# A change to a kernel

A Trainium2 kernel in raw Bass. Each change is traced through the code before it is run; then its result is given, and at the end why.

## The inputs

From the reference program:

~~~python
kernel_name = 'mk_gnn_resnorm_d4_gnn_r16_e4ee1d'
~~~

The reference program's inputs, by name, type and shape:

~~~text
x: float32 [6250, 64]
src: int32 [200000]
dst: int32 [200000]
edge_attr_16: float32 [200000, 16]
edge_attr_8: float32 [200000, 8]
edge_weight: float32 [200000]
L0_gnn_W_rad1: float32 [8, 64]
L0_gnn_b_rad1: float32 [64]
L0_gnn_W_rad2: float32 [64, 64]
L0_gnn_b_rad2: float32 [64]
L0_gnn_W_sph1: float32 [16, 64]
L0_gnn_b_sph1: float32 [64]
L0_gnn_W_sph2: float32 [64, 64]
L0_gnn_b_sph2: float32 [64]
L0_gnn_Wq: float32 [64, 64]
L0_gnn_Wk: float32 [64, 64]
L0_gnn_Wv: float32 [64, 64]
L2_gnn_W1: float32 [32, 68]
L2_gnn_b1: float32 [32]
L2_gnn_W2: float32 [6, 32]
L2_gnn_b2: float32 [6]
L3_gnn_W1: float32 [64, 64]
L3_gnn_b1: float32 [64]
L3_gnn_W2: float32 [64, 64]
L3_gnn_b2: float32 [64]
~~~

## The kernel

This version passes the check below. Parts that the changes do not touch are left out, as marked.

~~~python
import concourse.bass as bass
from concourse import mybir
from contextlib import ExitStack, nullcontext
import numpy as np
F32, BF16, I32, I16, U8 = mybir.dt.float32, mybir.dt.bfloat16, mybir.dt.int32, mybir.dt.int16, mybir.dt.uint8
ALU, ACT, AX = mybir.AluOpType, mybir.ActivationFunctionType, mybir.AxisListType
N_NODES, D = 6250, 64
N_EDGES = 200000
NB = 50
NL = N_NODES // NB
TE = 125
NT = N_EDGES // TE
G = 8
NG = NT // G
# ... lines 15 to 51 left out
def front(nc, io, tbl, key_rows, block_rows, sorted_rows, zeros, zeroed, x, ident, ident16, iota1, w_qkv, qkv, q_parts,
          kv_parts, qkv_rows, node_sums):
    QUAD = 4
    with ExitStack() as ctx:
        sb = lambda name, shape, dt: ctx.enter_context(nc.sbuf_tensor(f"front_{name}", shape, dt))
        pb = lambda name, shape: ctx.enter_context(nc.psum_tensor(f"front_{name}", shape, F32))
# ... lines 58 to 76 left out
        with nc.Block() as blk:
# ... lines 78 to 128 left out
            def _(dve):
# ... lines 130 to 185 left out
                for h in two:
                    at = slice(h * half, (h + 1) * half)
# ... lines 188 to 190 left out
def sort_edges(nc, io, tbl, key_rows, block_rows, sorted_rows, zeros, zeroed, n_spilled, n_pairs):
    with ExitStack() as ctx:
        sb = lambda name, shape, dt: ctx.enter_context(nc.sbuf_tensor(f"sort_{name}", shape, dt))
        pb = lambda name, shape: ctx.enter_context(nc.psum_tensor(f"sort_{name}", shape, F32))
# ... lines 195 to 198 left out
        before = sb("before", [TE, 2, TE], BF16)
# ... lines 200 to 245 left out
        with nc.Block() as blk:
            @blk.sync
            def _(sp):
# ... lines 249 to 259 left out
                def loads(u, edges):
                    sp.dma_start(key_row[u][:], key_rows[edges].rearrange("(a n) -> a n", a=1)
                                 .to_broadcast([TE, G * TE])).then_inc(loaded[u], 16)
                    sp.dma_start(block_row[u][:], block_rows[edges].rearrange("(a n) -> a n", a=1)
                                 .to_broadcast([NB, G * TE])).then_inc(loaded[u], 16)
# ... lines 265 to 305 left out
            def _(act):
                fill_zeros(act, sorted_rows, zeros, zeroed, ZERO_EARLY, ZERO_BY_ACT)
                act.wait_ge(const_in, N_CONST)
                def group(n, first):
                    u = 1 if first == 1 else n[1]
                    n = n[0]
                    for j in range(G):
# ... lines 313 to 320 left out
                        act.activation(count[(j + 1) % 2][:], ps_c[0:NB, 0:NB], ACT.Copy).then_inc(snapped, 1)
# ... lines 322 to 375 left out
            def _(dve):
# ... lines 377 to 399 left out
                STEPS = 12
                def places(g, it, u, done):
                    at = STEPS * g + 2 if done else STEPS * g + 1
# ... lines 403 to 446 left out
                at = STEPS * NG
# ... lines 448 to 458 left out
def project(nc, tag, x, weights, out, ident, n_out):
    with ExitStack() as ctx:
        sb = lambda name, shape, dt: ctx.enter_context(nc.sbuf_tensor(f"{tag}_{name}", shape, dt))
        pb = lambda name, shape: ctx.enter_context(nc.psum_tensor(f"{tag}_{name}", shape, F32))
# ... lines 463 to 470 left out
        with nc.Block() as blk:
            @blk.scalar
            def _(act):
                act.sem_inc(turned, 2)
                act.sem_inc(product, 2)
                with act.Fori(0, NB // 2) as it:
                    for u in two:
                        act.wait_ge(turned, 2 * it + (u + 1))
                        act.activation(block[u][:], x[:, bass.ds(2 * it + u, 1), :].rearrange("p a d -> p (a d)"),
                                       ACT.Copy).then_inc(staged, 1)
                    for u in two:
                        act.wait_ge(turned, 2 * it + (u + 3))
                        act.wait_ge(product, 2 * it + (u + 1))
                        act.activation(block_t[u][:], ps_t[u][0:D, 0:NL], ACT.Copy).then_inc(turned_sb, 1)
# ... lines 485 to 513 left out
def build_graph(nc, sorted_rows, q_parts, kv_parts, iota1, ident16, node_sums, w_all, hot_rows, src_rows, counts,
                counts_t):
    QW, ONES, REST, SUM, KEPT = 2, 2, 4, 5, 6
    RING = 5
    with ExitStack() as ctx:
        sb = lambda name, shape, dt: ctx.enter_context(nc.sbuf_tensor(f"graph_{name}", shape, dt))
        pb = lambda name, shape, dt=F32: ctx.enter_context(nc.psum_tensor(f"graph_{name}", shape, dt))
# ... lines 521 to 544 left out
        looked, qws, products, alphas, msgs = (sem(n) for n in ("looked", "qws", "products", "alphas", "msgs"))
# ... lines 546 to 575 left out
        with nc.Block() as blk:
# ... lines 577 to 648 left out
            def _(act):
                def turn(x):
                    act.wait_ge(turned, x.n + 1)
                    if x.j == 0 and (x.it is not None or x.load >= 2):
                        act.wait_ge(looked, x.n - Q_LOAD)
                        act.wait_ge(stored_s[x.b], 16 * x.loads_before(1))
                    act.activation(hot_t[x.b][:, :, :, x.s, :].rearrange("p e t v d -> p e t (v d)"),
                                   ps_t[x.g % 2][:].rearrange("p e t v d -> p e t (v d)"),
                                   ACT.Copy).then_inc(turned_sb, 1)
                def keep_weights(x):
                    act.activation(w_all[:, x.rows(), x.src()], edges[x.b][:, :, :, W], ACT.Copy)
                def keep_ones(x):
                    if x.it is not None or x.g >= RING:
                        act.wait_ge(summed, x.n - (RING - 1))
                    act.activation(parts[x.g % RING][:, :, D:MW:MW - 1 - D].rearrange("p (t v) c -> p t v c", t=2),
                                   edges[x.b][:, :, x.s, W:W + 2], ACT.Copy).then_inc(ones_kept, 1)
                def keep_counts(x, v):
# ... lines 666 to 669 left out
                    act.activation(st_t[x.b][:, 2 * x.j + v, :, :], ps_c[v][:, 1], ACT.Copy).then_inc(counts_sb, 1)
# ... lines 671 to 684 left out
            def _(pe):
# ... lines 686 to 705 left out
                def look_up(x):
# ... lines 707 to 725 left out
                    last.then_inc(looked, 1)
# ... lines 727 to 755 left out
            def _(dve):
# ... lines 757 to 762 left out
                def one_hots(x):
# ... lines 764 to 769 left out
                    if x.j == 0:
                        dve.wait_ge(lanes_kept, x.load + 1 if x.it is None else
# ... lines 772 to 777 left out
                def q_times_w(x):
                    dve.wait_ge(looked, x.n + 1)
# ... lines 780 to 795 left out
                def message(x):
# ... lines 797 to 799 left out
                    dve.tensor_tensor(parts[x.g % RING][:, :, 0:D].rearrange("p b (a c) -> p b a c", c=8),
                                      ps_kv[x.g % 2][:, :, D:2 * D].rearrange("p b (a c) -> p b a c", c=8),
                                      alpha[:].rearrange("p (b a) -> p b a", b=4).unsqueeze(3)
                                      .to_broadcast([128, 4, 8, 8]), ALU.mult).then_inc(msgs, 1)
# ... lines 804 to 809 left out
                dve.tensor_copy(iota2[:], iota1[:].unsqueeze(2).to_broadcast([128, 128, 2])).then_inc(iota_made, 1)
                dve.wait_ge(iota_made, 1)
                def step(x, new):
# ... lines 813 to 815 left out
                    if new and x.j == 0 and old is not None:
# ... lines 817 to 819 left out
                    if (last := x.back(KEPT)) is not None and last.sp == QUADS - 1:
                        add_sums(last)
                    if old is not None and (new and x.j > 0 or not new and old.g < N_QUADS):
                        sum_heads(old)
                    if (now := x.back(QW)) is not None and (new or now.g < N_QUADS):
                        q_times_w(now)
                    if old is not None and (new or old.g < N_QUADS):
                        message(old)
                    if now is not None and (new or now.g < N_QUADS):
# ... lines 829 to 836 left out
def spill_messages(nc, io, sorted_rows, qkv_rows, y_rows, y_sb, n_spilled, ident):
    YW = D + 2
    with ExitStack() as ctx:
        sb = lambda name, shape, dt: ctx.enter_context(nc.sbuf_tensor(f"spill_{name}", shape, dt))
        pb = lambda name, shape, dt=F32: ctx.enter_context(nc.psum_tensor(f"spill_{name}", shape, dt))
        sem = ctx.enter_context(Semaphores(nc))
        edges = sb("edges", [TE, ROW], F32)
        before = sb("before", [TE, TE], F32)
# ... lines 845 to 848 left out
        same, earlier = sb("same", [TE, TE], F32), sb("earlier", [TE, TE], F32)
        seen, spare = sb("seen", [TE, 1], F32), sb("spare", [TE, 1], F32)
        qw, alpha = sb("qw", [TE, D], F32), sb("alpha", [TE, 8], F32)
        msg = sb("msg", [TE, YW], F32)
# ... lines 853 to 858 left out
        with nc.Block() as blk:
# ... lines 860 to 892 left out
            def _(pe):
                n = pe.value_load(n_spilled[0:1, 0:1], min_val=1, max_val=NT + 1)
                with pe.Fori(0, n) as t:
                    pe.wait_ge(loaded, 16 * t + 16)
                    nc.tensor.matmul(ps_id[0:TE, 0:TE], edges[:, DST:DST + 1].to_broadcast([TE, TE]),
                                     ident[0:TE, 0:TE], start=True, stop=True).then_inc(row_ids, 1)
                    pe.wait_ge(matched, t + 1)
                    nc.tensor.matmul(ps_sum[0:TE, 0:YW], same[:], msg[:], start=True, stop=True).then_inc(summed, 1)
            @blk.vector
            def _(dve):
                n = dve.value_load(n_spilled[0:1, 0:1], min_val=1, max_val=NT + 1)
                dve.wait_ge(const, 64)
                with dve.Fori(0, n) as t:
# ... lines 906 to 925 left out
                    dve.tensor_tensor(msg[:, 0:D].rearrange("p (a c) -> p a c", c=8),
                                      of_src[:, 2 * D:3 * D].rearrange("p (a c) -> p a c", c=8),
                                      alpha[:].unsqueeze(2).to_broadcast([TE, 8, 8]), ALU.mult)
                    dve.tensor_copy(msg[:, D + 1:YW], edges[:, ONE:ONE + 1])
                    link(dve.tensor_copy(msg[:, D:D + 1], edges[:, W:W + 1]))
# ... lines 931 to 955 left out
def layer_norm(nc, tag, x, add, scale, tmp, out=None, out_rows=None):
    with ExitStack() as ctx:
# ... lines 958 to 962 left out
        wide = lambda a: a[:].unsqueeze(2).to_broadcast([NL, NB, D])
        with nc.Block() as blk:
            @blk.vector
            def _(dve):
# ... lines 967 to 971 left out
                link(dve.scalar_tensor_tensor(x[:], add, scale, x[:], ALU.mult, ALU.add))
# ... lines 973 to 985 left out
            if out_rows is not None:
# ... lines 987 to 1003 left out
def wide(col):
    return col[:].unsqueeze(2).to_broadcast([NL, NB, D])
CHUNK = 10
N_CHUNKS = NB // CHUNK
BY_ACT = 8
LOADS = ((0, 20), (20, 50))
class Spilled:
    ZB = 3
    def __init__(self, nc, ctx, sem, tag, io, sorted_rows, rows, y_rows, n_pairs, ident, gather, scatter, factor,
# ... lines 1013 to 1018 left out
        self.before, self.lane_col = sb("before", [TE, TE], F32), sb("lane_col", [TE, 1], F32)
        self.zeros = sb("zeros", [TE, YB // self.ZB * D if start_rows is None else D], F32)
        self.from_at, self.to = sb("from_at", [TE, 2], I32), sb("to", [TE, 2], I32)
        self.of_node = sb("of_node", [TE, 2, D], F32)
        self.same, self.earlier = sb("same", [TE, 2, TE], F32), sb("earlier", [TE, 2, TE], F32)
        self.seen, self.spare = sb("seen", [TE, 2], F32), sb("spare", [TE, 2], F32)
        self.msg, self.total = sb("msg", [TE, 2, D], F32), sb("total", [TE, 2, D], F32)
        self.ps = ctx.enter_context(nc.psum_tensor(f"{tag}_ps_spill", [128, 512], F32))
# ... lines 1027 to 1038 left out
    def clear(self, pool, first):
        if first:
            pool.memset(self.zeros[:], 0.0).then_inc(self.cleared, 1)
            pool.wait_ge(self.cleared, 1)
        pool.dma_start(self.y_rows.rearrange("(p z b) c -> p z (b c)", z=self.ZB, b=YB // self.ZB),
                       self.zeros[:].unsqueeze(1).to_broadcast([TE, self.ZB, YB // self.ZB * D])).then_inc(self.zeroed, 16)
# ... lines 1045 to 1055 left out
    def on_pool(self, pool, k, n, y_sb):
        pool.wait_ge(self.table, 32 * k + 32)
        pool.wait_ge(self.zeroed, 16 * k + (16 if self.start_rows is None else 48))
# ... lines 1059 to 1081 left out
    def on_tensor(self, pe, k, n):
        nc = self.nc
        with pe.Fori(0, n) as t:
            m = k * n + t
            pe.wait_ge(self.got, m * 16 + 16)
            for i in range(2):
                last = nc.tensor.matmul(self.ps[0:TE, i * TE:(i + 1) * TE],
                                        self.edges[:, i, self.scatter:self.scatter + 1].to_broadcast([TE, TE]),
# ... lines 1090 to 1092 left out
            for i in range(2):
                last = nc.tensor.matmul(self.ps[0:TE, 256 + i * D:256 + (i + 1) * D], self.same[:, i, :],
                                        self.msg[:, i, :], start=True, stop=True, skip_group_check=True)
            last.then_inc(self.summed, 1)
    def on_vector(self, dve, k, n):
        STEPS = 6
        with dve.Fori(0, n) as t:
# ... lines 1100 to 1108 left out
            link(dve.tensor_tensor(self.same[:], self.ps[0:TE, 0:2 * TE].rearrange("p (i e) -> p i e", i=2),
                                   self.edges[:, :, self.scatter:self.scatter + 1].to_broadcast([TE, 2, TE]), ALU.is_equal))
            link(dve.tensor_tensor(self.earlier[:], self.same[:], self.before[:].unsqueeze(1).to_broadcast([TE, 2, TE]),
                                   ALU.mult))
            link(dve.tensor_reduce(self.seen[:], self.earlier[:], AX.X, ALU.max))
            link(dve.scalar_tensor_tensor(self.spare[:], self.lane_col[:].to_broadcast([TE, 2]), float(N_NODES), ids,
# ... lines 1115 to 1118 left out
            link(dve.tensor_tensor(self.msg[:], self.of_node[:],
                                   self.edges[:, :, self.factor:self.factor + 1].to_broadcast([TE, 2, D]), ALU.mult))
            dve.sem_inc(self.matched, 1)
            dve.wait_ge(self.summed, m + 1)
            dve.tensor_copy(self.total[:].rearrange("p i d -> p (i d)"), self.ps[0:TE, 256:256 + 2 * D])\
# ... lines 1124 to 1126 left out
def pair_rows(p):
    return slice(2 * p, 2 * p + 2) if isinstance(p, int) else bass.ds(2 * p, 2)
def one_row(a, p, u):
    if len(a.shape) == 2:
        return a[:, 2 * p + u:2 * p + u + 1] if isinstance(p, int) else a[:, bass.ds(2 * p + u, 1)]
    return a[:, 2 * p + u, :] if isinstance(p, int) else \
        a[:, bass.ds(2 * p + u, 1), :].rearrange("p a d -> p (a d)")
class Beside:
# ... lines 1135 to 1140 left out
    def end(self):
        for _ in self.steps:
            pass
def spread(nc, tag, n_passes, matrix, gather, scatter, io, sorted_rows, rows, y_rows, n_pairs,
           ident, ident16, xs, parts, sums, y_sb, before_vector, post, n_steps, own_edges):
    PAIRS = NB // 2
    HR = NB // 2
    DVE_S = 13
    SPILL_AT, LATE, TWICE = 2, 6, 20
    assert TWICE - LATE + 2 * (PAIRS - TWICE) == PAIRS - 1
    EARLY = NB - 2
    with ExitStack() as ctx:
        sb = lambda name, shape, dt: ctx.enter_context(nc.sbuf_tensor(f"{tag}_{name}", shape, dt))
        pb = lambda name, shape, dt=F32: ctx.enter_context(nc.psum_tensor(f"{tag}_{name}", shape, dt))
# ... lines 1155 to 1158 left out
        ps = [pb(f"ps{u}", [128, 512]) for u in two]
# ... lines 1160 to 1162 left out
        first, step, posted, taken = sem("first"), sem("step"), sem("posted"), sem("row_taken")
        number = lambda k, p, u: k * NB + u + 2 * p
        at_start = lambda k, p: k == 0 and isinstance(p, int) and p == 0
        with nc.Block() as blk:
            @blk.sync
            def _(sp):
# ... lines 1169 to 1173 left out
                def pair(k, p):
                    for u in two:
                        for h in two:
                            if not at_start(k, p):
                                for by in (cast_a, cast_v):
                                    sp.wait_ge(by, 2 * number(k, p, u) + (h + 1 - 4))
                                    sp.sem_inc(taken, 1)
                            load(slice(2 * p + u, 2 * p + u + 1) if isinstance(p, int) else bass.ds(2 * p + u, 1), u, h)
                for k in range(n_passes):
                    pair(k, 0)
                    with sp.Fori(1, PAIRS) as p:
# ... lines 1185 to 1195 left out
            def _(act):
                def pair(k, p):
                    for u in two:
                        if not at_start(k, p):
                            act.wait_ge(row_done, number(k, p, u) - 1)
                        for h in two:
                            act.wait_ge(loaded[u][h], k * 16 * PAIRS + 16 * p + 16)
                            act.activation(cast[u][h][:, DVE_S:HR, :], mat[u][h][:, DVE_S:HR, :], ACT.Copy)\
                               .then_inc(cast_a, 1)
                for k in range(n_passes):
                    pair(k, 0)
                    act.wait_ge(posted, PAIRS * (k + 1))
                    spilled.write_table(act, xs)
                    with act.Fori(1, PAIRS) as p:
                        pair(k, p)
            @blk.tensor
            def _(pe):
                n = spilled.count(pe)
                def blocks(k, p, u, begin, end):
                    for b in range(begin, end):
                        if b in (0, HR):
                            for by in (cast_a, cast_v):
                                pe.wait_ge(by, 2 * number(k, p, u) + (b // HR + 1))
                        if isinstance(p, int) and p == 0 and u == 0 and b % 10 == 0:
                            pe.wait_ge(posted, PAIRS * k + min(b + 10, EARLY) // 2)
                        last = nc.tensor.matmul(ps[u][:, 0:3 * D], cast[u][b // HR][0:NL, b % HR, :],
# ... lines 1222 to 1224 left out
                def own(k, p, u):
                    row = parts[k % 2][:, 2 * p + u] if isinstance(p, int) else \
                        parts[k % 2][:, bass.ds(2 * p + u, 1)].rearrange("p a i d -> p (a i) d")
                    return nc.tensor.matmul(ps[u][:, 0:3 * D], ident16[0:NL, :], row.rearrange("p i d -> p (i d)"),
                                            start=False, stop=True)
                def pair(k, p):
                    for u in two:
                        if not at_start(k, p):
                            pe.wait_ge(row_kept, number(k, p, u) - 1)
# ... lines 1234 to 1237 left out
                def first_pair(k):
                    for u in two:
                        if k > 0:
                            pe.wait_ge(row_kept, number(k, 0, u) - 1)
                        blocks(k, 0, u, 0, EARLY)
                    pe.wait_ge(posted, PAIRS * k + PAIRS)
# ... lines 1244 to 1248 left out
                for k in range(n_passes):
                    first_pair(k)
                    with pe.Fori(1, SPILL_AT + 1) as p:
                        pair(k, p)
                    spilled.on_tensor(pe, k, n)
                    with pe.Fori(SPILL_AT + 1, PAIRS) as p:
                        pair(k, p)
            @blk.vector
            def _(dve):
                n = spilled.count(dve)
                dve.wait_ge(spilled.const, 32)
                before_vector(dve, Chain(dve, first, 0, 0))
                dve.sem_inc(posted, PAIRS)
                def steps(k, p):
                    at = PAIRS * sum(n_steps(j) for j in range(k)) + n_steps(k) * p
                    i = [0]
                    def link(ins):
                        i[0] += 1
                        ins.then_inc(step, 1)
                        dve.wait_ge(step, at + i[0])
                    dve.wait_ge(row_kept, number(k, p, 1) + 1)
# ... lines 1270 to 1272 left out
                def cast_half(k, p, u, h):
                    dve.wait_ge(loaded[u][h], k * 16 * PAIRS + 16 * p + 16)
                    dve.tensor_copy(cast[u][h][:, 0:DVE_S, :], mat[u][h][:, 0:DVE_S, :]).then_inc(cast_v, 1)
                def pair(k, p, by_row, at_once, ahead):
                    for u in two:
                        dve.wait_ge(row_done, number(k, p, u) + 1)
                        dve.tensor_reduce(one_row(sums, p, u), ps[u][0:NL, 0:3 * D].rearrange("p (i d) -> p d i", i=3),
                                          AX.X, ALU.add).then_inc(row_kept, 1)
                        for h in two:
                            if not isinstance(p, int) or p < PAIRS - 1:
                                cast_half(k, p + 1, u, h)
                            elif k < n_passes - 1:
                                cast_half(k + 1, 0, u, h)
                            by_row[u].go(at_once)
                        if by_row[0] is not by_row[1]:
                            by_row[u].end()
                    by_row[1].end()
                    ahead.end()
# ... lines 1291 to 1294 left out
                for k in range(n_passes):
                    for p in range(LATE):
                        if p == 0 and k > 0:
                            Beside(steps(k - 1, PAIRS - 1)).end()
                        pair(k, p, (none, none), 0, none)
                        if p == SPILL_AT:
# ... lines 1301 to 1305 left out
                    for p in range(TWICE, PAIRS):
                        a = TWICE - LATE + 2 * (p - TWICE)
                        pair(k, p, (Beside(steps(k, a)), Beside(steps(k, a + 1))), 4, none)
                Beside(steps(n_passes - 1, PAIRS - 1)).end()
def smooth(nc, io, sorted_rows, rows, y_rows, n_pairs, ident, ident16, x, out, dinv, xs, parts, y_sb, w_all, hot_rows,
           src_rows, x_rows, start_rows):
    PASSES = 3
# ... lines 1313 to 1315 left out
    PAIRS = NB // 2
    RING = 5
    ADD = 3
    SPILL_AT, LATE, TWICE = 1, 4, 22
    assert TWICE - LATE + 2 * (PAIRS - TWICE) == PAIRS - 1
    with ExitStack() as ctx:
        sb = lambda name, shape, dt: ctx.enter_context(nc.sbuf_tensor(f"smooth_{name}", shape, dt))
        pb = lambda name, shape, dt=F32: ctx.enter_context(nc.psum_tensor(f"smooth_{name}", shape, dt))
# ... lines 1324 to 1327 left out
        w_rows = [sb(f"w_rows{u}", [128, NB], F32) for u in two]
        msg = [sb(f"msg{c}", [128, CHUNK, D], F32) for c in range(RING)]
        rest = [sb(f"rest{c}", [128, CHUNK, D], F32) for c in range(RING)]
        last_part = [sb(f"last_part{c}", [128, CHUNK, D], BF16) for c in range(RING)]
# ... lines 1332 to 1336 left out
            sb(n, [NL, NB], F32) for n in ("less_by_scale", "of_norm", "less_square", "less_scale"))
        ps_a = [pb(f"ps_a{u}", [128, 512]) for u in two]
        ps_v = [pb(f"ps_v{u}", [128, 512]) for u in two]
        ps_s = [pb(f"ps_s{u}", [128, 512]) for u in two]
        spilled = Spilled(nc, ctx, sem, "smooth", io, sorted_rows, rows, y_rows, n_pairs, ident, SRC, DST, W, start_rows)
        hot_in = [[sem(f"hot_in{u}{i}") for i in two] for u in two]
        src_in = [[sem(f"src_in{u}{i}") for i in two] for u in two]
        looked_a, looked_v, scaled_a, scaled_v, w_kept, firsts, rests = (
            sem(n) for n in ("looked_a", "looked_v", "scaled_a", "scaled_v", "w_kept", "firsts", "rests"))
        chunk_done, sums_kept = sem("chunk_done"), sem("sums_kept")
# ... lines 1347 to 1352 stand in the diff
        with nc.Block() as blk:
            @blk.sync
            def _(sp):
                spilled.load_consts(sp)
                def load(row, u, i):
                    a, b = LOADS[i]
                    sp.dma_start(src[u][i][:].rearrange("p s d -> p (s d)"),
                                 src_rows[row, :, a:b, :].rearrange("a p s d -> (a p) (s d)")).then_inc(src_in[u][i], 16)
                    sp.dma_start(hot[u][i][:].rearrange("p s d v -> p (s d v)"),
                                 hot_rows[row, :, a:b, :].rearrange("a p s d -> (a p) (s d)")).then_inc(hot_in[u][i], 16)
                def rows_from(p, k):
                    for u in two:
                        for i in two:
                            sp.wait_ge(chunk_done, 2 * N_CHUNKS * p + (N_CHUNKS * (k * NB + u - 2) + LOADS[i][1] // CHUNK))
# ... lines 1367 to 1371 left out
                for k in range(PASSES):
                    with sp.Fori(1 if k == 0 else 0, PAIRS) as p:
                        rows_from(p, k)
            @blk.gpsimd
            def _(pool):
                n = spilled.count(pool)
                spilled.begin(pool, y_sb, start_made)
                for k in range(PASSES):
                    spilled.on_pool(pool, k, n, y_sb)
                    pool.wait_ge(spilled.y_in, 16 * k + 16)
                    if k < PASSES - 1:
                        spilled.begin_again(pool)
            @blk.scalar
            def _(act):
                def chunk(k, p, u, c):
                    g = 5 * u + c
                    row = row_of(k, p, u)
                    number = 2 * N_CHUNKS * p + (k * NB * N_CHUNKS + g)
                    at = msg[c]
                    if not (k == 0 and isinstance(p, int) and u == 0):
                        act.wait_ge(chunk_done, number - (RING - 1))
                    act.wait_ge(looked_a, number + 1)
# ... lines 1394 to 1399 stand in the diff
                    to_row = out[:, bass.ds(2 * p + u, 1), :].rearrange("p a d -> p (a d)") if not isinstance(p, int) \
                        else out[:, 2 * p + u, :]
                    act.activation(to_row, ps_s[u][0:NL, 0:D], ACT.Copy).then_inc(sums_kept, 1)
                def root(k, p):
                    act.wait_ge(normed, k * PAIRS + p + 1)
                    act.activation(norm[:], norm[:], ACT.Sqrt).then_inc(rooted, 1)
                def keep_weights(k, p, u):
# ... lines 1407 to 1413 stand in the diff
                def pair(k, p, roots):
                    is_first = k == 0 and isinstance(p, int) and p == 0
                    for u in two:
                        act.wait_ge(w_kept, row_of(k, p, u) + 1)
                        for c in range(N_CHUNKS):
                            chunk(k, p, u, c)
                            if c == 1 and u == 0 and not is_first:
                                keep_weights(k, p, 1)
                                act.wait_ge(w_kept, row_of(k, p, 1) + 1)
                            if c == 1 and u == 1:
                                if not isinstance(p, int) or p < PAIRS - 1:
                                    keep_weights(k, p + 1, 0)
                                elif k < PASSES - 1:
# ... lines 1427 to 1429 left out
                            if c == ADD - 1 and u == 0 and not is_first:
                                if isinstance(p, int) and p == 0:
                                    keep_sums(k - 1, PAIRS - 1, 1)
# ... lines 1433 to 1436 left out
                        if isinstance(p, int) and p == 0 and u == 0:
                            act.wait_ge(posted, PAIRS * (k + 1))
                            spilled.write_table(act, xs if k == 0 else x)
                    if k == PASSES - 1 and isinstance(p, int) and p == 1:
                        act.wait_ge(spilled.table, 32 * PASSES)
# ... lines 1442 to 1445 left out
                for k in range(PASSES):
                    pair(k, 0, {(0, ADD - 1): (k - 1, PAIRS - 1)} if k > 0 else {})
# ... lines 1448 to 1451 left out
                    for p in range(TWICE, PAIRS):
                        a = TWICE - LATE + 2 * (p - TWICE)
                        pair(k, p, {(0, 2): (k, a), (1, 2): (k, a + 1)})
                keep_sums(PASSES - 1, PAIRS - 1, 1)
                root(PASSES - 1, PAIRS - 1)
            @blk.tensor
            def _(pe):
                n = spilled.count(pe)
                def look_up(k, p, u, c):
                    g = N_CHUNKS * u + c
                    row = row_of(k, p, u)
                    number = N_CHUNKS * row + c
                    if isinstance(p, int) and p == 0 and u == 0:
# ... lines 1465 to 1474 stand in the diff
                                last = nc.tensor.matmul(ps[g % 2][:, (i - first) * D:(i - first + 1) * D],
                                                        src[u][t][0:NL, at, :], parts[k % 2][:, c * CHUNK + i, j, :],
                                                        start=j == 0, stop=j == 2, skip_group_check=True)
                        last.then_inc(looked, 1)
                def add_up(k, p, u, c):
                    row = row_of(k, p, u)
                    number = N_CHUNKS * row + c
                    if c * CHUNK in (LOADS[0][0], LOADS[1][0]):
                        pe.wait_ge(hot_in[u][part_of(c * CHUNK)[0]], 16 * PAIRS * k + 16 * p + 16)
                    pe.wait_ge(rests, number + 1)
                    if c == 0 and not (isinstance(row, int) and row < 2):
                        pe.wait_ge(sums_kept, row - 1)
                    if c == 0:
                        for j in range(3):
                            own = parts[k % 2][:, row - k * NB, j, :] if isinstance(row, int) else \
                                parts[k % 2][:, bass.ds(u + 2 * p, 1), j, :].rearrange("p a d -> p (a d)")
                            nc.tensor.matmul(ps_s[u][:, 0:D], ident16[0:NL, :], own, start=j == 0, stop=False)
                    for i in range(CHUNK):
                        t, at = part_of(c * CHUNK + i)
                        for j, part in enumerate((high(msg[c]), high(rest[c]), last_part[c][:])):
                            last = nc.tensor.matmul(ps_s[u][:, 0:D], hot[u][t][:, at // 2, :, at % 2], part[:, i, :],
                                                    start=False,
                                                    stop=c == N_CHUNKS - 1 and i == CHUNK - 1 and j == 2)
                    last.then_inc(chunk_done, 1)
                def pair(k, p):
                    for u in two:
                        for c in range(N_CHUNKS):
# ... lines 1502 to 1504 left out
                            elif u == 1:
                                add_up(k, p, 0, c - ADD + N_CHUNKS)
                            elif not isinstance(p, int) or p > 0:
                                add_up(k, p - 1, 1, c - ADD + N_CHUNKS)
                            elif k > 0:
                                add_up(k - 1, PAIRS - 1, 1, c - ADD + N_CHUNKS)
                for k in range(PASSES):
                    for p in range(LATE):
                        pair(k, p)
                        if p == SPILL_AT:
                            spilled.on_tensor(pe, k, n)
                    with pe.Fori(LATE, PAIRS) as p:
                        pair(k, p)
                for c in range(N_CHUNKS - ADD, N_CHUNKS):
                    add_up(PASSES - 1, PAIRS - 1, 1, c)
            @blk.vector
            def _(dve):
                n = spilled.count(dve)
                dve.wait_ge(spilled.const, 32)
                link = Chain(dve, first, 0, 0)
# ... lines 1525 to 1529 left out
                dve.sem_inc(posted, PAIRS)
# ... lines 1531 to 1535 left out
                def post(k, p):
                    b = pair_rows(p)
                    row = lambda a, u: a[:, bass.ds(2 * p + u, 1)] if not isinstance(p, int) else                         a[:, 2 * p + u:2 * p + u + 1]
                    row_x = lambda a, u: row(a, u).rearrange("p a d -> p (a d)")
                    is_last = k == PASSES - 1
                    at = STEPS * PAIRS * k + (LAST_STEPS if is_last else STEPS) * p
                    i = [0]
                    def link(ins):
                        i[0] += 1
                        ins.then_inc(step, 1)
                        dve.wait_ge(step, at + i[0])
# ... lines 1547 to 1554 left out
                    dve.wait_ge(rooted, k * PAIRS + p + 1)
# ... lines 1556 to 1569 left out
                        assert i[0] == LAST_STEPS
                        return
                    to_part = lambda j: parts[(k + 1) % 2][:, b, j, :]
                    link(dve.tensor_copy(to_part(0), x[:, b, :]))
                    yield
                    link(dve.tensor_tensor(left[:], x[:, b, :], to_part(0), ALU.subtract))
                    yield
                    link(dve.tensor_copy(to_part(1), left[:]))
                    yield
                    link(dve.tensor_tensor(to_part(2), left[:], to_part(1), ALU.subtract))
                    assert i[0] == STEPS
# ... lines 1581 to 1589 stand in the diff
                    dve.tensor_tensor(msg[c][:, BY_ACT:CHUNK, :],
                                      ps_v[(u * N_CHUNKS + c) % 2][:, 0:(CHUNK - BY_ACT) * D].rearrange("p (s d) -> p s d", d=D),
                                      w_rows[u][:, c * CHUNK + BY_ACT:(c + 1) * CHUNK].unsqueeze(2)
                                      .to_broadcast([128, CHUNK - BY_ACT, D]), ALU.mult).then_inc(scaled_v, 1)
                def pair(k, p, by_row, at_once, let_go, ahead):
                    for u in two:
                        beside = by_row[u]
                        for c in range(N_CHUNKS):
                            number = N_CHUNKS * row_of(k, p, u) + c
# ... lines 1599 to 1613 stand in the diff
                               .then_inc(rests, 1)
                            beside.go(at_once)
                            if c == 0 and u == 0:
                                ahead.end()
# ... lines 1618 to 1624 stand in the diff
                    for p in range(1, LATE):
# ... lines 1626 to 1632 stand in the diff
                    if k == PASSES - 1:
                        dve.wait_ge(x_in, 32)
                    with dve.Fori(LATE, TWICE) as p:
                        beside = Beside(post(k, p - LATE))
                        pair(k, p, (beside, beside), 1, ((1, 0),), none)
                    for p in range(TWICE, PAIRS):
                        a = TWICE - LATE + 2 * (p - TWICE)
                        pair(k, p, (Beside(post(k, a)), Beside(post(k, a + 1))), 2, ((0, 3), (1, 3)), none)
                Beside(post(PASSES - 1, PAIRS - 1)).end()
def coefficients(nc, io, x, tmp, coeff):
    P, HD2 = 6, 32
    M = N_NODES * D
    with ExitStack() as ctx:
        sb = lambda name, shape, dt=F32: ctx.enter_context(nc.sbuf_tensor(f"coeff_{name}", shape, dt))
        pb = lambda name, shape: ctx.enter_context(nc.psum_tensor(f"coeff_{name}", shape, F32))
# ... lines 1648 to 1653 left out
        ps_f, ps_m, ps_v, ps_h = (pb(n, [128, 512]) for n in ("ps_f", "ps_m", "ps_v", "ps_h"))
        ps_c = pb("ps_c", [128, 512])
        loaded, step, product, acted, cleared = (sem(n) for n in ("loaded", "step", "product", "acted", "cleared"))
        with nc.Block() as blk:
            @blk.sync
            def _(sp):
                for dst, src in ((w1, io["L2_gnn_W1"]), (w1t, io["L2_gnn_W1_t"][0:D, :]), (w2t, io["L2_gnn_W2_t"]),
                                 (b1, io["L2_gnn_b1"].rearrange("(p a) -> p a", a=1)),
                                 (b2, io["L2_gnn_b2"].rearrange("(a n) -> a n", a=1).to_broadcast([NL, P]))):
# ... lines 1663 to 1667 left out
            def _(pe):
# ... lines 1669 to 1674 left out
                nc.tensor.matmul(ps_v[0:NL, 0:1], ones[:], sq[:], start=True, stop=True).then_inc(product, 1)
# ... lines 1676 to 1678 left out
                nc.tensor.matmul(ps_c[0:NL, 0:P], h[:].to_broadcast([HD2, NL]), w2t[:], start=True, stop=True)\
# ... lines 1680 to 1687 left out
            def _(dve):
# ... lines 1689 to 1701 left out
                link(dve.tensor_scalar(stats[:, 1:2], ps_v[0:HD2, 0:1], 1.0 / (M - 1), None, ALU.mult))
# ... lines 1703 to 1718 left out
def polynomial(nc, shared, ident16, x, result, dis, coeff, xs, parts, sums, y_sb, rest, counts_t):
    PASSES = 5
    with ExitStack() as ctx:
# ... lines 1722 to 1724 left out
        twice, by_coeff = sb("twice", [NL, NB], F32), sb("by_coeff", [NL, PASSES, NB], F32)
        both = (parts, parts2)
        def before_vector(dve, link):
            dve.tensor_tensor(twice[:], dis[:], dis[:], ALU.mult)
            for k in range(PASSES):
# ... lines 1730 to 1733 left out
        def post(dve, link, k, p):
# ... lines 1735 to 1742 left out
            if k == PASSES - 1:
                return
            link(dve.tensor_tensor(xs[:, b, :], z[:], twice[:, b].unsqueeze(2).to_broadcast([NL, 2, D]), ALU.mult))
# ... lines 1746 to 1755 left out
        spread(nc, "poly", PASSES, counts_t, DST, SRC, *shared, ident16, xs, both, sums, y_sb, before_vector, post,
               lambda k: 2 if k == PASSES - 1 else 7, False)
def convolve(nc, tag, shared, ident16, h, out, bias, relu, dinv, xs, parts, sums, y_sb, rest, counts):
    with ExitStack() as ctx:
# ... lines 1760 to 1763 left out
        def post(dve, link, k, p):
# ... lines 1765 to 1767 left out
            link(dve.tensor_tensor(z[:], z[:], dinv[:, b].unsqueeze(2).to_broadcast([NL, 2, D]), ALU.mult))
            yield
            link(dve.tensor_tensor(z[:] if relu else out[:, b, :], z[:],
                                   bias[:].unsqueeze(1).to_broadcast([NL, 2, D]), ALU.add))
# ... lines 1772 to 1777 left out
def load_layer3(nc, io, w, bias):
    with ExitStack() as ctx:
        loaded = ctx.enter_context(Semaphores(nc))("w3_loaded")
        with nc.Block() as blk:
            @blk.sync
            def _(sp):
                for i in range(2):
                    sp.dma_start(w[i][:], io[f"L3_gnn_W{i + 1}"]).then_inc(loaded, 16)
                    sp.dma_start(bias[i][:], io[f"L3_gnn_b{i + 1}"].rearrange("(a n) -> a n", a=1)
                                 .to_broadcast([NL, D])).then_inc(loaded, 16)
# ... lines 1788 to 1830 left out
        both = sb("sums_rest", [NL, 2, NB, D], F32)
# ... lines 1832 to 1882 left out
~~~

## The check

Each version is built for the chip and then run in the instruction-level simulator with its race detector on. The run must end, and the outputs must be finite and agree with the reference within bounds. A version can fail by a data race, a semaphore race, a deadlock, NaN or inf, wrong values, a read of memory that it has not written, or a refusal by the build. The simulator fills memory that was never written with NaN and refuses most reads of bytes that still belong to an earlier tile.

## Change 1, to the kernel above

~~~diff
--- before.py
+++ after.py
@@ -1347,6 +1347,7 @@
         step, normed, rooted, posted, taken = (sem(n) for n in ("step", "normed", "rooted", "posted", "taken"))
         first, start_made, x_kept, x_in = sem("first"), sem("start_made"), sem("x_kept"), sem("x_in")
         row_of = lambda k, p, u: k * NB + u + 2 * p
+        by_dve = lambda k, p, g: N_CHUNKS * p + (N_CHUNKS * k * PAIRS + (g + 1) // 2)
         part_of = lambda b: (0, b) if b < LOADS[0][1] else (1, b - LOADS[1][0])
         STEPS, LAST_STEPS = 12, 8
         high = lambda a: a[:].bitcast(BF16)[:, :, 1::2]
@@ -1394,6 +1395,11 @@
                     for i in range(BY_ACT):
                         last = act.activation(at[:, i, :], ps_a[g % 2][:, i * D:(i + 1) * D], ACT.Copy,
                                               scale=w_rows[u][:, c * CHUNK + i:c * CHUNK + i + 1])
+                    if g % 2 == 0:
+                        act.wait_ge(looked_v, number + 1)
+                        for i in range(BY_ACT, CHUNK):
+                            last = act.activation(at[:, i, :], ps_v[0][:, (i - BY_ACT) * D:(i - BY_ACT + 1) * D], ACT.Copy,
+                                                  scale=w_rows[u][:, c * CHUNK + i:c * CHUNK + i + 1])
                     last.then_inc(scaled_a, 1)
                 def keep_sums(k, p, u):
                     act.wait_ge(chunk_done, N_CHUNKS * row_of(k, p, u) + N_CHUNKS)
@@ -1407,7 +1413,7 @@
                     if not (k == 0 and isinstance(p, int) and p == 0):
                         done = N_CHUNKS * (row_of(k, p, u) - 1 - u) if u == 0 else N_CHUNKS * row_of(k, p, 0)
                         act.wait_ge(scaled_a, done)
-                        act.wait_ge(scaled_v, done)
+                        act.wait_ge(scaled_v, by_dve(k, p, -6 if u == 0 else -1))
                     w_row = w_all[:, 2 * p + u, :] if isinstance(p, int) else \
                         w_all[:, bass.ds(2 * p + u, 1), :].rearrange("p a s -> p (a s)")
                     act.activation(w_rows[u][:], w_row, ACT.Copy).then_inc(w_kept, 1)
@@ -1465,10 +1471,12 @@
                         pe.wait_ge(posted, k * PAIRS + (c + 1) * CHUNK // 2)
                     if c * CHUNK in (LOADS[0][0], LOADS[1][0]):
                         pe.wait_ge(src_in[u][part_of(c * CHUNK)[0]], 16 * PAIRS * k + 16 * p + 16)
-                    for ps, first, end, scaled, looked in ((ps_a, 0, BY_ACT, scaled_a, looked_a),
-                                                           (ps_v, BY_ACT, CHUNK, scaled_v, looked_v)):
+                    for ps, first, end, looked in ((ps_a, 0, BY_ACT, looked_a), (ps_v, BY_ACT, CHUNK, looked_v)):
                         if not (isinstance(number, int) and number < 2):
-                            pe.wait_ge(scaled, number - 1)
+                            if ps is ps_a:
+                                pe.wait_ge(scaled_a, number - 1)
+                            elif g % 2 == 1:
+                                pe.wait_ge(scaled_v, by_dve(k, p, g - 2))
                         for i in range(first, end):
                             t, at = part_of(c * CHUNK + i)
                             for j in range(3):
@@ -1581,9 +1589,11 @@
                     dve.sem_inc(posted, 1)
                     yield
                 def scale(k, p, u, c):
+                    if (N_CHUNKS * u + c) % 2 == 0:
+                        return
                     number = N_CHUNKS * row_of(k, p, u) + c
                     dve.wait_ge(looked_v, number + 1)
-                    if c == 0:
+                    if c < 2:
                         dve.wait_ge(w_kept, row_of(k, p, u) + 1)
                     if not (isinstance(number, int) and number < RING):
                         dve.wait_ge(chunk_done, number - (RING - 1))
@@ -1599,15 +1609,11 @@
                             if (u, c) in let_go:
                                 beside.held = False
                             dve.wait_ge(scaled_a, number + 1)
-                            dve.wait_ge(scaled_v, number + 1)
+                            if (N_CHUNKS * u + c) % 2 == 1:
+                                dve.wait_ge(scaled_v, by_dve(k, p, N_CHUNKS * u + c))
                             dve.tensor_tensor(rest[c][:], msg[c][:], high(msg[c]), ALU.subtract).then_inc(firsts, 1)
                             if c + 1 < N_CHUNKS or u == 0:
                                 scale(k, p, u + (c + 1) // N_CHUNKS, (c + 1) % N_CHUNKS)
-                            elif not isinstance(p, int) or p < PAIRS - 1:
-                                if not (isinstance(p, int) and p == SPILL_AT):
-                                    scale(k, p + 1, 0, 0)
-                            elif k < PASSES - 1:
-                                scale(k + 1, 0, 0, 0)
                             beside.go(at_once)
                             dve.wait_ge(firsts, number + 1)
                             dve.tensor_tensor(last_part[c][:], rest[c][:], high(rest[c]), ALU.subtract)\
@@ -1618,7 +1624,6 @@
                         if by_row[0] is not by_row[1]:
                             beside.end()
                     by_row[1].end()
-                scale(0, 0, 0, 0)
                 for k in range(PASSES):
                     none = Beside(iter(()))
                     pair(k, 0, (none, none), 0, (), Beside(post(k - 1, PAIRS - 1)) if k > 0 else none)
@@ -1626,7 +1631,6 @@
                         pair(k, p, (none, none), 0, (), none)
                         if p == SPILL_AT:
                             spilled.on_vector(dve, k, n)
-                            scale(k, p + 1, 0, 0)
                     dve.wait_ge(spilled.y_in, 16 * k + 16)
                     if k == 0:
                         dve.wait_ge(x_kept, 32)
~~~

### Trace

1. Hunks in order.
   - `by_dve` is a new counting helper.
   - ACT `chunk`: for even g it also waits `looked_v` and scales slots 8 and 9 from `ps_v[0]` into `msg[c]`. `scaled_a` is then incremented by the slot 9 operation.
   - `keep_weights`: the `scaled_v` threshold changes.
   - PE `look_up`: the wait for `ps_v` changes, with none of its own for even g.
   - DVE `scale`: returns on even g, and waits `w_kept` when `c < 2`.
   - DVE `pair`: waits `scaled_v` only on odd g and drops the scale of the next pair's chunk 0.
   - The seed `scale(0, 0, 0, 0)` and the scale after the spill are removed.

2. Parity. `number = 250k + 10p + g` with g = 5u + c, so number and g share parity. DVE reads `ps_v[(u * N_CHUNKS + c) % 2]`, which is now always bank tensor 1. ACT reads `ps_v[0]`, and PE writes `ps_v[g % 2]`. The three agree.

3. Which chunks does DVE still scale? `scale` is called after `rest` for g+1, with g = 0..8 in each pair. At (u,c) = (0,0) it gives g=1, at (0,2) g=3, at (0,4) u=1,c=0 so g=5, at (1,1) g=7, at (1,3) g=9. That is five increments of `scaled_v` per pair and 125 per pass. Every removed call had u=0, c=0 and therefore g=0, which ACT now covers. No chunk is missed and none is scaled twice.

4. `by_dve = 5p + 125k + (g+1)//2`. For g=1 it gives 1, for g=9 it gives 5. For g=-1 it gives 5p+125k, all earlier pairs. For g=-6, Python's (-5)//2 is -3, so p=1, k=0 gives 2: g=1 and g=3 of pair 0, exactly the DVE users of `w_rows[0]`. A middle trip p=10 gives 47 = 45+2. Across a pass, (1,0,-6) gives 122 = 24·5+2. `keep_weights` for u=1 waits 5p, which covers g=5, 7, 9 of the previous pair. The ACT readers of `w_rows`, slots 8 and 9 included, are covered by the unchanged `scaled_a` threshold.

5. Can PE overwrite `ps_v[0]` while ACT still reads it? For even g the branch `elif g % 2 == 1` puts no wait before the `ps_v` matmuls. The `ps_a` turn of the same `look_up` runs first and does `pe.wait_ge(scaled_a, number - 1)`, which means chunk number-2 is finished. That increment now sits on the slot 9 read of `ps_v[0]`. The Trainium skill gives ScalarE a strict FIFO, and the earlier slots precede it there. For number = 12 the wait is 11, so chunk 10 is done. Closed by the `ps_a` wait.

6. Odd g: g=1 of pair p waits `by_dve(k, p, -1)` = 5p+125k, so g=9 of the previous pair has been read. g=3 waits one more, g=1 itself. Number 1 needs none. ACT on bank 0 and DVE on bank 1 touch different PSUM tensors of 2 KiB each, so there is no bank conflict.

7. Are slots 8 and 9 of `msg[c]` free when ACT writes them? The previous content belongs to chunk number-5, of odd parity, written by DVE and read by DVE `rest` and PE `add_up`. ACT waits `chunk_done >= number - 4`, so PE has finished number-5, which itself waited `rests`. The wait is skipped for k=0, integer p, u=0, which can include p=1 as printed. There `looked_a >= number + 1` remains: PE runs `look_up(8)` and then `add_up(5)` before `look_up(10)`, and the Trainium skill states that matmuls start and complete in program order. So number 10 is ordered after `add_up(5)`. In the other direction, an odd chunk on DVE overwrites ACT's slots behind its own `chunk_done` wait.

8. Removing `scale` on even chunks also removes DVE's `chunk_done` wait, which protected `rest[c]` and `last_part[c]` from being rewritten under PE reads. For number = 6, DVE waits `scaled_a >= 7`; ACT issued that chunk after `chunk_done >= 2`, so chunk 1 is consumed. For number = 10 the chain is `add_up(5)`, `looked_a` 11, `scaled_a` 11, then the `rest` write. Both orderings pass through semaphores.

9. Data for `rest`: an even chunk needs slots 0..9 from ACT, and `scaled_a >= number + 1` now counts the slot 9 write. An odd chunk waits `scaled_a` and `scaled_v >= by_dve(k,p,g)`, its own increment. Weights: the first odd chunk is c=1 for u=0 and c=0 for u=1, so `c < 2` reaches both. ACT already waits `w_kept` at the head of each u.

10. Deadlock at the start: PE looks up chunk 0 with no scale wait, both `looked_a` and `looked_v` reach 1, ACT scales ten slots, DVE makes `rest` 0 and then scales chunk 1 once `looked_v` is 2. In steady state ACT's added wait on `looked_v` follows `looked_a` on PE with no new PE wait between for even g. DVE `scale(n+1)` needs `looked_v` n+2, behind `add_up(n-3)` and `rests` n-2, already given, and `chunk_done` n-3, already reachable.

11. Spill at p=1: PE runs `on_tensor` before pair 2's lookups and DVE runs `on_vector` after pair 1. DVE's next pair starts only afterwards, waiting on ACT's chunk 20, and ACT merely waits for PE. Pass boundary: `ahead.end()` waits for a root that ACT reaches around chunk 2 of pair 0. The lookups to g=2 need `posted` 25k+15, and 24 pairs have posted. Chunk 1's `ps_v` needs `scaled_v` 125k, given in the previous pass. ACT chunk 2 needs no odd scale of its own. No cycle appears. ACT lines 1448–1451 and lines 1135 to 1140 of the `Beside` class are left out.

12. Operand legality: the new `activation` reads fp32 [128, 64] PSUM, writes fp32 SBUF and uses a [128, 1] scale, the form of its eight neighbours. No space is added.

13. Weighing: the riskiest access is ACT's read of `ps_v[0]` with no own guard on PE, closed by `pe.wait_ge(scaled_a, number - 1)` just ahead on the same queue. Next is DVE's rewrite of `rest[c]`, ordered through `scaled_a`. Products and order of sums are unchanged apart from the engine of two slots. The forecast is a pass.

Verdict before the run: it passes the check (chance of passing: 88 in 100).

### Result

The version passed the check. It also gave the right result on a Trainium2 chip.

## Why change 1 passed

A near version failed with a data race:

~~~text
PsumBankConflict: PSUM bank conflict (core 0): DVE READ(smooth_ps_v0) and the earlier Activation READ(smooth_ps_v0) both use PSUM bank 2, partitions 0-31, and nothing orders them: the earlier instruction is Activation instruction #5978 and engine DVE is only synchronized with Activation instructions through #5968.
Prior Instruction I-27897 : ACT Activation wait:S[looked_v]>=1 out=[dt.float32@smooth_msg0_set+512:[[640, 128], [1, 64]]] in=[dt.float32@smooth_ps_v0_set:[[512, 128], [1, 64]], 0, dt.float32@smooth_w_rows0_set+8:[[50, 128], [1, 1]], 0] func=ActivationFunctionType.Copy  update:S[scaled_a]++1
[cut]
~~~

From that version to this one (the hunks that bear on the fault; 5 others are left out):

~~~diff
--- before.py
+++ after.py
@@ -1393,9 +1394,12 @@
                     act.wait_ge(looked_a, number + 1)
                     for i in range(BY_ACT):
-                        act.activation(at[:, i, :], ps_a[g % 2][:, i * D:(i + 1) * D], ACT.Copy,
+                        last = act.activation(at[:, i, :], ps_a[g % 2][:, i * D:(i + 1) * D], ACT.Copy,
                                               scale=w_rows[u][:, c * CHUNK + i:c * CHUNK + i + 1])
-                    act.wait_ge(looked_v, number + 1)
-                    act.activation(at[:, BY_ACT, :], ps_v[g % 2][:, 0:D], ACT.Copy,
-                                   scale=w_rows[u][:, c * CHUNK + BY_ACT:c * CHUNK + BY_ACT + 1]).then_inc(scaled_a, 1)
+                    if g % 2 == 0:
+                        act.wait_ge(looked_v, number + 1)
+                        for i in range(BY_ACT, CHUNK):
+                            last = act.activation(at[:, i, :], ps_v[0][:, (i - BY_ACT) * D:(i - BY_ACT + 1) * D], ACT.Copy,
+                                                  scale=w_rows[u][:, c * CHUNK + i:c * CHUNK + i + 1])
+                    last.then_inc(scaled_a, 1)
                 def keep_sums(k, p, u):
                     act.wait_ge(chunk_done, N_CHUNKS * row_of(k, p, u) + N_CHUNKS)
@@ -1468,8 +1472,10 @@
                     if c * CHUNK in (LOADS[0][0], LOADS[1][0]):
                         pe.wait_ge(src_in[u][part_of(c * CHUNK)[0]], 16 * PAIRS * k + 16 * p + 16)
-                    for ps, first, end, scaled, looked in ((ps_a, 0, BY_ACT, scaled_a, looked_a),
-                                                           (ps_v, BY_ACT, CHUNK, scaled_v, looked_v)):
+                    for ps, first, end, looked in ((ps_a, 0, BY_ACT, looked_a), (ps_v, BY_ACT, CHUNK, looked_v)):
                         if not (isinstance(number, int) and number < 2):
-                            pe.wait_ge(scaled, number - 1)
+                            if ps is ps_a:
+                                pe.wait_ge(scaled_a, number - 1)
+                            elif g % 2 == 1:
+                                pe.wait_ge(scaled_v, by_dve(k, p, g - 2))
                         for i in range(first, end):
                             t, at = part_of(c * CHUNK + i)
@@ -1584,13 +1590,16 @@
                     yield
                 def scale(k, p, u, c):
+                    if (N_CHUNKS * u + c) % 2 == 0:
+                        return
                     number = N_CHUNKS * row_of(k, p, u) + c
                     dve.wait_ge(looked_v, number + 1)
-                    if c == 0:
+                    if c < 2:
                         dve.wait_ge(w_kept, row_of(k, p, u) + 1)
                     if not (isinstance(number, int) and number < RING):
                         dve.wait_ge(chunk_done, number - (RING - 1))
-                    dve.tensor_scalar(msg[c][:, CHUNK - 1, :], ps_v[(u * N_CHUNKS + c) % 2][:, D:2 * D],
-                                      w_rows[u][:, (c + 1) * CHUNK - 1:(c + 1) * CHUNK], None, ALU.mult)\
-                       .then_inc(scaled_v, 1)
+                    dve.tensor_tensor(msg[c][:, BY_ACT:CHUNK, :],
+                                      ps_v[(u * N_CHUNKS + c) % 2][:, 0:(CHUNK - BY_ACT) * D].rearrange("p (s d) -> p s d", d=D),
+                                      w_rows[u][:, c * CHUNK + BY_ACT:(c + 1) * CHUNK].unsqueeze(2)
+                                      .to_broadcast([128, CHUNK - BY_ACT, D]), ALU.mult).then_inc(scaled_v, 1)
                 def pair(k, p, by_row, at_once, let_go, ahead):
                     for u in two:
~~~

The version holds because each `ps_v` tensor now has one reader. ACT reads only `ps_v[0]`, under `if g % 2 == 0:`. DVE's `scale` returns on even g, so it reads only `ps_v[1]`.

In the near version both engines read `ps_v[g % 2]` for every chunk: ACT slot 8 from columns `0:D`, DVE slot 9 from `D:2 * D`. For these reads both waited on `looked_v`, which orders each after PE and neither against the other; DVE's `w_kept` and `chunk_done` waits do not cover ACT's read of the same chunk. The message names that pair: a DVE READ and an ACT READ of `smooth_ps_v0`, bank 2, partitions 0-31, with ACT waiting `S[looked_v]>=1`. Disjoint columns do not help. The rule is in the message and in the Trainium skill's PSUM page: two engines on one bank and quadrant collide, reads against reads included.

The second delicate place is PE's refill of `ps_v[0]`, which has no `scaled_v` wait for even g. It is covered by `pe.wait_ge(scaled_a, number - 1)`, issued for `ps_a` just before, because `last.then_inc(scaled_a, 1)` now sits on the slot 9 read. For odd g, `by_dve(k, p, g - 2)` counts five DVE increments per pair. No run shows what dropping these waits would do.

The trace in hindsight. The forecast was right. Steps 2 and 6 decided it: ACT on `ps_v[0]`, DVE on `ps_v[1]`. Step 6's "bank 0" and "bank 1" are tensor indices, not PSUM banks: the near version's message puts `smooth_ps_v0` in PSUM bank 2. Step 5 closed PE's overwrite, and the `by_dve` values recount correctly.

Step 7's "The wait is skipped for k=0, integer p, u=0, which can include p=1 as printed" holds: the skip condition does not test the value of p, and ACT's `if k == PASSES - 1 and isinstance(p, int) and p == 1:` expects an integer p of 1, though that call must stand in left-out lines 1448–1451. The step does not name p = 22 to 24 of pass 0, from `range(TWICE, PAIRS)`, where the wait is skipped too and the same chain has to serve. Its fallback chain, `add_up(5)` before `look_up(10)`, also rests on left-out lines 1502 to 1504.

Step 11 leaned on the left-out ACT lines and `Beside`; the pass settles the deadlock doubt in the simulator, and the separate chip run gave the right result.

To carry over. When work on a PSUM tensor is divided between ScalarE and VectorE, check that no bank and quadrant has both as unordered readers, even at disjoint columns. Then recount each wait whose increments became fewer or moved to the other engine.
